# A change to a kernel

A Trainium2 kernel in raw Bass. Each change is traced through the code before it is run; then its result is given, and at the end why.

## The inputs

From the reference program:

~~~python
kernel_name = 'mk_adaln_d1_jaxref_r4_e0b12a'
_drawn_inputs = setup_inputs
def setup_inputs(seed: int=0):
    np.random.seed(seed)
    _w = jnp.asarray
    def _L0_attn_setup():
        import jax, jax.numpy as jnp
        import numpy as np
        key = jax.random.key(seed)
        k1, k2, k3 = jax.random.split(key, 3)
        N, S, D = (8, 512, 256)
        x = jax.random.normal(k1, (N, S, D), dtype=jnp.float32)
        std = np.sqrt(2.0 / D).astype(np.float32)
        w_lhs = jax.random.normal(k2, (1, 1, D), dtype=jnp.float32) * std
        w_rhs = jax.random.normal(k3, (1, 1, D), dtype=jnp.float32) * std
        return {'x': x, 'w_lhs': w_lhs, 'w_rhs': w_rhs}
    _L0_attn_in = _L0_attn_setup()
    def _L0_ffn_setup():
        import jax, jax.numpy as jnp
        import numpy as np
        HIDDEN = 256
        INTER = 1024
        key = jax.random.key(seed)
        k1, k2, k3, k4, k5 = jax.random.split(key, 5)
        hidden_states = jax.random.normal(k1, (4, 512, HIDDEN), dtype=jnp.float32)
        W1 = jax.random.normal(k2, (HIDDEN, INTER), dtype=jnp.float32) * (1.0 / np.sqrt(HIDDEN))
        b1 = jax.random.normal(k3, (INTER,), dtype=jnp.float32) * 0.02
        W2 = jax.random.normal(k4, (INTER, HIDDEN), dtype=jnp.float32) * (1.0 / np.sqrt(INTER))
        b2 = jax.random.normal(k5, (HIDDEN,), dtype=jnp.float32) * 0.02
        return {'hidden_states': hidden_states, 'W1': W1, 'b1': b1, 'W2': W2, 'b2': b2}
    _L0_ffn_in = _L0_ffn_setup()
    _L0_c = _w((lambda *s: np.random.randn(*s).astype(np.float32) * 0.05)(8, 256))
    _L0_wmod = _w((lambda *s: np.random.randn(*s).astype(np.float32) * 0.05)(256, 6 * 256) * 256 ** (-0.5))
    _d = {'L0_attn_x': _L0_attn_in['x'], 'L0_attn_w_lhs': _L0_attn_in['w_lhs'], 'L0_attn_w_rhs': _L0_attn_in['w_rhs'], 'L0_ffn_W1': _L0_ffn_in['W1'], 'L0_ffn_b1': _L0_ffn_in['b1'], 'L0_ffn_W2': _L0_ffn_in['W2'], 'L0_ffn_b2': _L0_ffn_in['b2'], 'L0_c': _L0_c, 'L0_wmod': _L0_wmod}
    _x0 = _d['L0_attn_x']
    _d['L0_attn_x'] = jax.random.normal(jax.random.fold_in(jax.random.key(seed), 1), (8, 1024, 256), dtype=_x0.dtype)
    del _x0
    return _d
def setup_inputs(seed=0):
    import zlib
    import numpy as np
    out = dict(_drawn_inputs(seed))
    spreads = {}
    factors = {'L0_attn_w_lhs': 8.0, 'L0_attn_w_rhs': 8.0, 'L0_ffn_b1': 8.0, 'L0_ffn_b2': 8.0}
    for name, (base, spread) in spreads.items():
        noise = np.random.default_rng([zlib.crc32(name.encode()), seed]).standard_normal(out[name].shape)
        drawn = base * np.exp(spread * noise) if base else spread * noise
        out[name] = jnp.asarray(drawn.astype(out[name].dtype))
    for name, factor in factors.items():
        out[name] = (out[name] * factor).astype(out[name].dtype)
    return out
~~~

## The kernel

This version passes the check below. Parts that the changes do not touch are left out, as marked.

~~~python
from contextlib import ExitStack
import concourse.bass as bass
from concourse import mybir
F32 = mybir.dt.float32
F32R = mybir.dt.float32r
ALU = mybir.AluOpType
ACT = mybir.ActivationFunctionType
AX = mybir.AxisListType
P = 128
EPS = 1e-5
BEFORE_STEPS = {
    "pe": """
        MA.0+ T0.0+ MF.1+ MF.0+ SA.0+ T0.1+
    """,
    "act": """
        MA.0+ T0.0+ T0.1+
    """,
    "dve": """
        L1.0+ SI.0+ N0.0+ L1.1+ T0.0+ N0.1+ T0.1+
    """,
    "pool": """
        L1.0+ N0.0+ L1.1+ N0.1+
    """,
    "sp": """
    """,
}
FIRST_STEPS = {
    "pe": """
        MF.2 MF.3 SC.0 SC.1 MD.0 SC.2 SC.3 SC.4 SC.5 MB.0 SC.6 SC.7 AU.0 AU.1 AV.0 WR.0 AV.1 MB.1 AV.2 AV.3 AV.4
        AV.5 AV.6 AV.7 TP.0
    """,
    "act": """
        WS.0 N1.0+ EU.0 EU.1 EU.2 EX.0 MC.0 EU.3 L1.0+ EX.1 EX.2 TH.0+ EX.3 N1.1+ EX.4 EX.5 RL.0+ EX.6 N2.0
        EX.7 TH.1+ RL.1+ T2.0
    """,
    "dve": """
        MF.0 WQ.0 SC.0 SC.1 L1.0+ SC.2 GA.0 SC.3 BH.0+ SC.4 SC.5 SU.0 SU.1 SC.6 SC.7 SU.2 SB.0 SB.1 SU.3 SB.2
        L1.1+ AV.0 SB.3 SB.4 AV.1 AV.2 BH.1+ SB.5 AV.3 TH.0+ SB.6 AV.4 SB.7 XG.0 AV.5 AV.6 TH.1+ AV.7 XG.1
        T2.0 VO.0
    """,
    "pool": """
        L1.0+ WS.0 XC.0 WQ.0 L1.1+ XC.1 XC.2 XC.3 L2.0 L2.1
    """,
    "sp": """
        GB.0 SH.0+ AM.0 XT.1+ RH.0+ SH.1+ RH.1+ X0.0+
    """,
}
SECOND_STEPS = {
    "pe": """
        SC.0 SC.1 F.0- SC.2 F.1- SC.3 F.2- SC.4 SC.5 G.0- F.3- F.4- SC.6 F.5- G.1- G.2- SC.7 F.6- G.3- F.7-
        G.4- G.5- G.6- G.7- F.8- F.9- F.10- G.8- F.11- AV.0 AV.1 F.12- F.13- G.9- AV.2 G.10- G.11- F.14- AV.3
        F.15- AV.4 AV.5 G.12- G.13- AV.6 AV.7 G.14- G.15-
    """,
    "act": """
        N2.1- VN.0 F.0- F.1- V.0 F.2- VN.1 F.3- T2.1- F.4- N1.0+ F.5- F.6- V.1 F.7- L1.0+ MP.0 F.8- F.9- EX.0
        SM.0 EX.1 SM.1 F.10- EX.2 F.11- N1.1+ EX.3 SM.2 TH.0+ F.12- MP.1 SM.3 F.13- EX.4 SM.4 EX.5 SM.5 TH.1+
        N2.0 EX.6 SM.6 EX.7 SM.7 F.14- F.15- MC.0 RL.0+ RL.1+ T2.0
    """,
    "dve": """
        SC.0 XG.2- B2.1- SC.1 XG.3- VL.0 SC.2 SC.3 ST.0 V.0 QT.0 SC.4 ST.1 VL.1 L1.0+ SC.5 ST.2 ST.3 T2.1-
        SC.6 SC.7 QT.1 MX.0 V.1 BH.0+ VP.0+ OUT.0- SB.0 SB.1 L1.1+ SB.2 SM.0 SM.1 SB.3 MX.1 MX.2 AV.0 AV.1
        SM.2 BH.1+ AV.2 XG.0 SB.4 SB.5 SM.3 TH.0+ SM.4 AV.3 SB.6 SM.5 AV.4 SB.7 B2.0 AV.5 SM.6 TH.1+ SM.7 AV.6
        AV.7 XG.1 OUT.1- T2.0
    """,
    "pool": """
        F.0- F.1- F.2- F.3- L1.0+ XC.0 F.4- XC.1 F.5- F.6- F.7- F.8- XC.2 F.9- L1.1+ F.10- F.11- L2.0 F.12-
# ... lines 67 to 73 left out
STEPS = {
# ... lines 75 to 99 left out
LAST_STEPS = {
# ... lines 101 to 124 left out
AFTER_STEPS = {
# ... lines 126 to 142 left out
class Phase:
    def __init__(self, orders, which, turn_base):
        suffixes = {"-": "prev", "+": "next"}
        self.steps = {}
        for engine, order in orders.items():
            self.steps[engine] = []
            for step in order.split():
                if suffixes.get(step[-1], "this") in which:
                    kind, number = step.rstrip("+-").split(".")
                    self.steps[engine].append((kind, int(number)))
        self.has = which
        self.turn_base = turn_base
        self.turns = [step for step in self.steps["dve"] if step[0] in ("TH", "T2")]
    def turn(self, b, kind, n):
        return self.turn_base(b) + self.turns.index((kind, n))
def phases(NB):
    made = {}
    def add(name, which, turn_base, steps):
        made[name] = Phase(steps, which, turn_base)
        return len(made[name].turns)
# ... lines 163 to 170 left out
def block_kernel(nc, x, w_lhs, w_rhs, W1, b1, W2, b2, cT, wmod, out):
    NB, ROWS, D = x.shape
    FF = W1.shape[1]
    T = ROWS // P
    DK = D // P
    FT = FF // P
    HR = ROWS // 2
    HT = T // 2
    QP = 32
    Q = P // QP
    RING = 3
    VW = D + 2
    VP = D + 4
    assert T == 8 and DK == 2 and FT == 8 and HR == 512 and NB >= 4
    NF = 2 * FT
    first_col = [P * j for j in range(T)]
    first_col[3], first_col[7] = 2 * P, 6 * P
    QCOLS = [(0, 1, 2), (1, 2, 3), (2, 3), (0, 3)]
    UPPER, TURNS = 26, 6
    PACKED = [0, 3, 6, 8]
    MAX_ORDER = [3, 0, 1, 2]
    PH = phases(NB)
    x_rows = x.rearrange("b (h t p) d -> b h p t d", p=P, h=2)
    out_rows = out.rearrange("b (h t p) d -> b h p t d", p=P, h=2)
    mod_rows = nc.dram_tensor("mod_rows", [NB, 4, D], F32, kind="Internal").ap()
    score_blocks = nc.dram_tensor("score_blocks", [2, P, Q * 2 * P], F32, kind="Internal").ap()
    quarter_blocks = nc.dram_tensor("quarter_blocks", [2, P, Q * TURNS * QP], F32, kind="Internal").ap()
    max_rows = nc.dram_tensor("max_rows", [2, P, HT], F32, kind="Internal").ap()
    block_rows = nc.dram_tensor("block_rows", [P, D * HT], F32, kind="Internal").ap()
    with ExitStack() as ctx:
        sb = lambda name, shape, dt=F32: ctx.enter_context(nc.sbuf_tensor(name, shape, dt))
        psum = lambda name, shape: ctx.enter_context(nc.psum_tensor(name, shape, F32))
        sem = lambda name: ctx.enter_context(nc.semaphore(name))
        ident = sb("ident", [P, P])
        W1hi, W1lo = sb("W1hi", [P, DK, FF], F32R), sb("W1lo", [P, DK, FF], F32R)
        W2hi, W2lo = sb("W2hi", [P, FT, D], F32R), sb("W2lo", [P, FT, D], F32R)
# ... lines 207 to 210 left out
        attn_mod, gb_b2, gb_all = sb("attn_mod", [P, 2, D]), sb("gb_b2", [P, D]), sb("gb_all", [P, D])
        S = sb("S", [P, T, ROWS])
# ... lines 213 to 219 left out
        with nc.sbuf_tensor("W1_sb", [P, DK, FF], F32) as W1_sb, nc.sbuf_tensor("W2_sb", [P, FT, D], F32) as W2_sb:
            pass
        with nc.sbuf_tensor("stage", [P, 2, Q, HT, 2, QP], F32) as stage, \
                nc.sbuf_tensor("stage_lr", [P, T, P], F32) as stage_lr, nc.sbuf_tensor("soft", [P, RING, T, P], F32) as soft:
            stage_q = [q.rearrange("p a b -> p (a b)")[:, 0:Q * TURNS * QP] for q in (soft[:, RING - 1], stage_lr[:])]
        Phi, Plo = sb("Phi", [P, RING, T, P], F32R), sb("Plo", [P, RING, T, P], F32R)
        with nc.sbuf_tensor("L_first", [P, DK, ROWS], F32) as L_first, nc.sbuf_tensor("R_first", [P, DK, ROWS], F32) as R_first:
# ... lines 227 to 229 left out
        with nc.sbuf_tensor("V_unsplit", [P, T, 2 * VP], F32) as V_unsplit:
            V_first = V_unsplit[:, :, VP:VP + VW]
        V = sb("V", [P, T, 2 * VP], F32R)
        sb("behind_V", [P, 96])
        x_cur = sb("x_cur", [P, T, D])
        x_mlp = sb("x_mlp", [P, T, D])
        ln_v, ln_t = sb("ln_v", [P, HT, D]), sb("ln_t", [P, HT, D])
# ... lines 237 to 245 left out
        mv2, nm2, rs2 = sb("mv2", [P, T, 2]), sb("nm2", [P, T]), sb("rs2", [P, T])
# ... lines 247 to 265 left out
        col = [psum("col0", [P, HR]), psum("col1", [P, HR])]
# ... lines 267 to 282 left out
        scale_mod_in, shift_mod_in, gb_b2_in, gb_in = sem("scale_mod_in"), sem("shift_mod_in"), sem("gb_b2_in"), sem("gb_in")
# ... lines 284 to 287 left out
        modT_mm, mod_mm, mod_step = sem("modT_mm"), sem("mod_mm"), sem("mod_step")
# ... lines 289 to 301 left out
        blocks_done, blocks_stored, turned, feat_mod = sem("blocks_done"), sem("blocks_stored"), sem("turned"), sem("feat_mod")
# ... lines 303 to 305 left out
        xc_done, xg_done = sem("xc_done"), sem("xg_done")
        ln1_stats, ln1_mv, ln1_eps, ln1_rstd, ln1_done = sem("ln1_stats"), sem("ln1_mv"), sem("ln1_eps"), sem("ln1_rstd"), sem("ln1_done")
        ln1_power, ln2_power = sem("ln1_power"), sem("ln2_power")
        ln2_eps, ln2_rstd, ln2_done = sem("ln2_eps"), sem("ln2_rstd"), sem("ln2_done")
# ... lines 310 to 317 left out
        def wait(eng, semaphore, value):
            if not (isinstance(value, int) and value <= 0):
                eng.wait_ge(semaphore, value)
        def wait_apart(eng, semaphore, value):
            eng.wait_ge(semaphore, value)
            eng.sem_inc(passed, 1)
        def over_batches(eng, part):
            part(-1, PH["before"])
            part(0, PH["first"])
            part(1, PH["second"])
            with eng.Fori(2, NB - 1) as b:
                part(b, PH["middle"])
            part(NB - 1, PH["last"])
            part(NB, PH["after"])
        block = ctx.enter_context(nc.Block())
        @block.sync
        def _(sp):
# ... lines 335 to 351 left out
            def store_blocks(turn):
                sp.wait_ge(blocks_done, turn + 1)
                sp.dma_start(block_rows, blocks[:]).then_inc(blocks_stored, 16)
            def load_turned(turn, without_dma):
                sp.wait_ge(blocks_stored, 16 * (turn - without_dma) + 16)
                for q in range(Q):
                    cols = slice(q * DK * P, (q + 1) * DK * P)
                    sp.dma_start(blocks[q * QP:(q + 1) * QP, :].rearrange("a (i f) -> a i f", i=Q),
                                 block_rows[:, cols].rearrange("(i a) f -> a i f", a=QP)).then_inc(turned, 16)
            def part(b, ph):
                f = b - 1
                for kind, n in ph.steps["sp"]:
# ... lines 364 to 410 left out
                    elif kind == "XT":
                        if n == 1 and ph is not PH["first"]:
                            sp.wait_ge(v_ln, HT * (2 * b + 1))
                        else:
                            sp.wait_ge(blocks_done, ph.turn(b, "TH", 0) + 1 if n == 1 else ph.turn(b, "T2", 1) + 1)
                        sp.dma_start(ln_t[:], x_rows[b + 1, n]).then_inc(ln1_in, 16)
                    elif kind == "X1":
                        sp.wait_ge(xg_done, T // 2 * b)
                        sp.dma_start(x_cur[:, HT:T, :], x_rows[b, 1]).then_inc(x_in[1], 16)
                    elif kind == "X0":
                        sp.wait_ge(xg_done, T // 2 * b + 2)
                        if ph is PH["first"]:
                            sp.wait_ge(ln2_done, 1)
                        sp.dma_start(x_cur[:, 0:HT, :], x_rows[b + 1, 0]).then_inc(x_in[0], 16)
                    elif kind == "O0":
                        sp.wait_ge(out_done, 4 * f + 2)
                        sp.dma_start(out_rows[f, 0], x_mlp[:, 0:HT, :]).then_inc(stored[0], 16)
                    elif kind == "OT":
                        sp.wait_ge(tile_out if n < HT - 1 else last_out, n + 1 if n < HT - 1 else 1)
                        sp.dma_start(out_rows[f, 1][:, n, :], x_mlp[:, HT + n, :]).then_inc(stored[1], 16)
                    elif kind == "O1":
                        if ph is PH["after"]:
# ... lines 433 to 435 left out
                        sp.dma_start(out_rows[f, 1][:, 2 * n:2 * n + 2, :],
                                     x_mlp[:, HT + 2 * n:HT + 2 * n + 2, :]).then_inc(stored[1], 16)
            part(0, PH["first"])
            part(1, PH["second"])
# ... lines 440 to 446 left out
        def _(pe):
            def wmod_part(kk, m, start, width):
                staged, at = (wmod_a, m * D) if m < 2 else (wmod_b, (m - 2) * D)
                return staged[:, kk, at + start:at + start + width]
            def keep_busy(count):
                for _ in range(count):
                    nc.tensor.matmul(score[0][:, 0:P], ident[:], ident[:], start=True, stop=True)
            def modulation_by_feature(part, modT):
                for k in range(DK):
                    for kk in range(DK):
                        last = nc.tensor.matmul(modT[:, k * NB:(k + 1) * NB], wmod_part(kk, part, k * P, P), siluT[:, kk, :],
                                                start=(kk == 0), stop=(kk == DK - 1))
                return last
            def part(b, ph):
                f = b - 1
                def second_layer(i):
# ... lines 463 to 465 left out
                    if i == 0:
                        pe.wait_ge(xg_done, T // 2 * f + T // 2)
                    elif it == 0 and apart:
                        pe.wait_ge(av_read, T * NB)
# ... lines 470 to 484 left out
                for kind, n in ph.steps["pe"]:
# ... lines 486 to 542 left out
                        if it == 0:
                            pe.wait_ge(feat_done, DK * (ph.turn_base(b) + half))
                        pe.wait_ge(col_read, NF * f + n + 1)
                        tile, cols = slice(it * P, (it + 1) * P), slice(half * HR, (half + 1) * HR)
                        for kk in range(DK):
                            nc.tensor.matmul(col[n % 2][:], W1hi[:, kk, tile], h2hi[:, kk, cols], start=(kk == 0), stop=False)
                            nc.tensor.matmul(col[n % 2][:], W1hi[:, kk, tile], h2lo[:, kk, cols], start=False, stop=False)
                            last = nc.tensor.matmul(col[n % 2][:], W1lo[:, kk, tile], h2hi[:, kk, cols], start=False, stop=(kk == DK - 1))
                        last.then_inc(col_done, 1)
                    elif kind == "G":
                        second_layer(n)
                    elif kind == "GT":
                        pe.wait_ge(hid_lo_done, NF * f + NF - 1)
                        pe.wait_ge(hid_hi_done, NF * f + NF)
                        for t in range(HT):
                            o, cols = last_acc[t], slice(t * P, (t + 1) * P)
                            for i in (NF - 2, NF - 1):
                                slot, it = i % RING, i % FT
                                nc.tensor.matmul(o, hid_hi[:, slot, cols], W2hi[:, it, :], start=False, stop=False, skip_group_check=True)
                                nc.tensor.matmul(o, hid_hi[:, slot, cols], W2lo[:, it, :], start=False, stop=False, skip_group_check=True)
                                if i == NF - 1 and t == 0:
                                    pe.wait_ge(last_lo_done, 1)
                                last = nc.tensor.matmul(o, hid_lo[:, slot, cols], W2hi[:, it, :], start=False, stop=(it == FT - 1), skip_group_check=True)
                            last.then_inc(tile_done, 1)
                    elif kind == "MA":
                        pe.wait_ge(pool_const, 2)
                        keep_busy(16)
                        pe.wait_ge(silu_step, 1)
                        pe.wait_ge(wmod_a_in, 16)
                        for at, m in enumerate((1, 0)):
                            last = modulation_by_feature(m, mod_a_ps[:, at * DK * NB:(at + 1) * DK * NB])
                            if at == 0:
                                keep_busy(1)
                        last.then_inc(modT_mm, 1)
                        keep_busy(1)
                    elif kind == "T0":
                        pe.wait_ge(v_first[n], HT)
                        if n == 1:
                            pe.wait_ge(modT_ready, 2)
                        for kk in range(DK):
                            for t in range(HT):
                                last = nc.tensor.transpose(featT_ps[n][kk][:, t * P:(t + 1) * P], V_first[:, n * HT + t, kk * P:(kk + 1) * P], ident[:])
                            last.then_inc(featT_done, 1)
                        if n == 0:
                            keep_busy(3)
                    elif kind == "SA":
                        pe.wait_ge(l_ready, DK)
                        pe.wait_ge(r_ready, DK)
                        for kk in range(DK):
                            nc.tensor.matmul(score[0][:, 0:HR], L_first[:, kk, 0:P], R_first[:, kk, 0:HR], start=(kk == 0), stop=(kk == DK - 1))
                    elif kind == "MF":
# ... lines 594 to 597 left out
                        if n == 3:
                            last.then_inc(modT_mm, 1)
                    elif kind == "MD":
                        pe.wait_ge(row_cols_ready, 1)
                        nc.tensor.transpose(by_batch_ps, row_cols, ident[:]).then_inc(mod_mm, 1)
                    elif kind == "WR":
                        pe.wait_ge(w_ready, 2)
# ... lines 605 to 610 left out
                    elif kind == "TP":
                        pe.wait_ge(ln2_done, 1)
                        for kk in range(DK):
                            for t in range(HT):
                                last = nc.tensor.transpose(first_turn[kk][:, t * P:(t + 1) * P], ln_t[:, t, kk * P:(kk + 1) * P], ident[:])
                            last.then_inc(featT_done if kk == 0 else blocks_done, 1)
                    elif kind == "AU":
                        if n == 0:
# ... lines 619 to 640 left out
                            nc.tensor.matmul(o, Phi[:, slot, t, :], V[:, t, 0:VW], start=(t == 0), stop=False)
                            nc.tensor.matmul(o[:, 0:D], Phi[:, slot, t, :], V[:, t, VP:VP + D], start=False, stop=False)
                        pe.wait_ge(plo_done, T * (b - 1) + n + 1)
                        for t in range(T):
                            last = nc.tensor.matmul(o, Plo[:, slot, t, :], V[:, t, VP:VP + VW], start=False, stop=(t == T - 1))
                        last.then_inc(av_done, 1)
            over_batches(pe, part)
        @block.scalar
        def _(act):
            act.wait_ge(c_in, 16)
            nc.scalar.activation(sig, cT_sb, ACT.Exp, scale=-1.0).then_inc(sig_step, 1)
            act.sem_inc(col_read, 2)
            def part(b, ph):
                f = b - 1
                for kind, n in ph.steps["act"]:
                    if kind == "F":
                        act.wait_ge(col_done, NF * f + n + 1)
                        if n >= 2:
                            act.wait_ge(hid_lo_done, NF * f + n - 1)
                        nc.scalar.activation(hid[:, n % 2, :], col[n % 2][:], ACT.Relu, bias=b1T[:, n % FT:n % FT + 1]).then_inc(col_read, 1)
                        act.wait_ge(col_read, NF * f + n + 3)
                        if n >= RING:
                            act.wait_ge(acc_done, NF * f + n - RING + 1)
                        nc.scalar.activation(hid_hi[:, n % RING, :], hid[:, n % 2, :], ACT.Copy).then_inc(hid_hi_done, 1)
                    elif kind in ("TH", "T2"):
                        mod = mod_a if kind == "TH" else mod_b
                        if kind == "TH":
                            act.wait_ge(mod_a_ready, b + 1)
                        else:
                            act.wait_ge(mod_b_ready, (b if n == 0 else f) + 1)
                        turn, cols = ph.turn(b, kind, n), slice(n * HR, (n + 1) * HR)
                        by_tensor = ph is PH["first"] and kind == "T2"
                        if not by_tensor:
                            act.wait_ge(turned, 16 * Q * (turn if ph is PH["first"] else turn - 1) + 16 * Q)
                        for kk in range(DK):
                            wait(act, feat_done, DK * turn + kk - 1)
                            rows, feature = featT[:, kk, :].rearrange("p (t i r) -> p t i r", t=HT, r=QP), by_feature[:, kk]
                            if by_tensor:
                                rows, feature = featT[:, kk, :], first_turn[kk]
                                act.wait_ge(featT_done if kk == 0 else blocks_done, 2 * DK + 1 if kk == 0 else turn + 1)
                            nc.scalar.activation(rows, feature, ACT.Identity, scale=mod[:, kk:kk + 1],
                                                 bias=mod[:, DK + kk:DK + kk + 1]).then_inc(feat_mod, 1)
                            act.wait_ge(feat_mod, DK * turn + kk + 1)
                            if kind == "TH":
                                if n == 0 and kk == 0:
                                    act.wait_ge(scores_done, T * b + T)
                                if ph is PH["first"] and n == 0 and kk == 0:
                                    act.wait_ge(roots_ready, 2)
                                nc.scalar.activation(Lhi[:, kk, cols], featT[:, kk, :], ACT.Copy, scale=root[:, kk:kk + 1])
                                nc.scalar.activation(Rhi[:, kk, cols], featT[:, kk, :], ACT.Copy, scale=root_r[:, kk:kk + 1]).then_inc(feat_hi, 1)
                            else:
                                nc.scalar.activation(h2hi[:, kk, cols], featT[:, kk, :], ACT.Copy).then_inc(feat_hi, 1)
                    elif kind == "MP":
                        act.wait_ge(scores_read, T * b + HT * (n + 1))
                        act.wait_ge(max_loaded, 16 * (2 * b + n - 1))
                        nc.scalar.activation(max_ps[:, n * HR:(n + 1) * HR].rearrange("p (a r) -> p a r", a=HT), max_in[n].rearrange("p (r a) -> p a r", a=HT), ACT.Copy).then_inc(max_done, 1)
                    elif kind == "RL":
                        cols = slice(n * HR, (n + 1) * HR)
                        for kk in range(DK):
                            act.wait_ge(feat_done, DK * ph.turn(b, "TH", n) + kk + 1)
                            nc.scalar.activation(Rlo[:, kk, cols], Llo[:, kk, cols].bitcast(F32), ACT.Copy, scale=sign_r[:, kk:kk + 1]).then_inc(right_lo, 1)
                    elif kind == "WS":
                        act.wait_ge(bias_in, 32)
                        act.wait_ge(w_in, 32)
                        nc.scalar.activation(W1hi[:], W1_sb[:], ACT.Copy).then_inc(w_hi_ready, 1)
                        nc.scalar.activation(W2hi[:], W2_sb[:], ACT.Copy).then_inc(w_hi_ready, 1)
                    elif kind == "L1" and n == 0:
                        nc.scalar.activation(mod_a[:], mod_cols[:, b + 1, 0:2 * DK], ACT.Copy).then_inc(mod_a_ready, 1)
                    elif kind == "MA":
                        act.wait_ge(modT_mm, 1)
                        modT = mod_a_ps.rearrange("p (n b) -> p b n", b=NB)
                        nc.scalar.activation(mod_cols[:, :, 0:DK], modT[:, :, 0:DK], ACT.Identity, bias=1.0).then_inc(modT_ready, 1)
# ... lines 713 to 731 left out
                    elif kind == "VN":
# ... lines 733 to 735 left out
                        for t in range(HT):
                            i = n * HT + t
                            nc.scalar.activation(ln_v[:, t, :], x_cur[:, i, :], ACT.Identity, scale=rs1[:, i:i + 1], bias=nb1[:, i:i + 1]).then_inc(v_mean, 1)
                    elif kind == "V":
                        act.wait_ge(v_ln, HT * (2 * b + n - 1))
# ... lines 741 to 767 left out
                    elif kind == "N2":
                        batch = b if n == 0 else f
                        if n == 1:
                            act.wait_ge(blocks_done, ph.turn_base(b))
                        elif "next" in ph.has:
                            act.wait_ge(blocks_done, ph.turn(b, "TH", 1) + 1)
                        else:
                            act.wait_ge(blocks_done, ph.turn(b, "T2", 1) + 1)
                        act.wait_ge(ln2_rstd, 2 * batch + n + 1)
                        for t in range(HT):
                            i = n * HT + t
                            last = nc.scalar.activation(ln_t[:, t, :], x_cur[:, i, :], ACT.Identity, scale=rs2[:, i:i + 1], bias=nb2[:, i:i + 1])
                        last.then_inc(ln2_done, 1)
            over_batches(act, part)
        @block.vector
        def _(dve):
            V_ = nc.vector
# ... lines 785 to 789 left out
            def silu():
                dve.wait_ge(sig_step, 1)
                V_.tensor_scalar(sig1, sig, 1.0, None, ALU.add).then_inc(sig_step, 1)
                dve.wait_ge(sig_step, 2)
                V_.reciprocal(sig2, sig1).then_inc(sig_step, 1)
                dve.wait_ge(sig_step, 3)
                V_.tensor_tensor(siluT, cT_sb, sig2, ALU.mult).then_inc(silu_step, 1)
            def modulation_by_feature(first, modT):
                modT = modT.rearrange("p (n b) -> p b n", b=NB)
                for n in range(2):
                    V_.tensor_scalar(mod_cols[:, :, (first + n) * DK:(first + n + 1) * DK], modT[:, :, n * DK:(n + 1) * DK],
                                     1.0 - n, None, ALU.add).then_inc(modT_ready, 1)
            def gates():
                g = mod_b_ps[:, 2 * DK * NB:4 * DK * NB].rearrange("p (m k b) -> p m k b", m=2, k=DK)
# ... lines 804 to 811 left out
                ga, gb = mags[:, 0, :, :], out[:, 2, :, :]
                V_.scalar_tensor_tensor(ga, signs[:, 0, :, :], -1.0, ga, ALU.add, ALU.mult).then_inc(mod_step, 1)
                V_.scalar_tensor_tensor(gb, signs[:, 1, :, :], -1.0, mags[:, 1, :, :], ALU.add, ALU.mult).then_inc(mod_step, 1)
                dve.wait_ge(mod_step, 6)
                mod = mod_cols[:].rearrange("p b (n k) -> p n k b", k=DK)
                V_.tensor_tensor(out[:, 0, :, :], mod[:, 0, :, :], ga, ALU.mult)
                V_.tensor_tensor(out[:, 1, :, :], mod[:, 1, :, :], ga, ALU.mult)
                V_.tensor_tensor(out[:, 3, :, :], gb, b2T[:].unsqueeze(2).broadcast_to([P, DK, NB]), ALU.mult).then_inc(row_cols_ready, 1)
            def part(b, ph):
                f = b - 1
                for kind, n in ph.steps["dve"]:
                    if kind == "SC":
                        if ph is PH["first"] and n == 7:
                            dve.wait_ge(modT_mm, 1)
                        dve.wait_ge(scores_done, T * b + n + 1)
                        if ph is PH["first"]:
# ... lines 828 to 844 left out
                    elif kind == "SU":
                        if n == 0:
                            dve.wait_ge(max_done, 1)
                        tile, most = S[:, 0:HT, n * P:(n + 1) * P], first_max[0][:, n * P:(n + 1) * P].unsqueeze(1)
                        V_.tensor_tensor(tile, tile, most.broadcast_to([P, HT, P]), ALU.subtract).then_inc(sub_upper, 1)
                    elif kind == "SB" and ph is PH["first"]:
                        if n == 0:
# ... lines 852 to 855 left out
                        tile, most = S[:, rows, n * P:(n + 1) * P], first_max[n // HT][:, n % HT * P:(n % HT + 1) * P].unsqueeze(1)
                        V_.tensor_tensor(tile, tile, most.broadcast_to(list(tile.shape)), ALU.subtract).then_inc(sub_done, 1)
                    elif kind == "SB":
                        tile, h, t = soft[:, n % RING, :, :], n // HT, n % HT
# ... lines 860 to 875 left out
                        if h == 0:
                            dve.wait_ge(scores_turned[n // 2], 16 * Q * b)
                            V_.tensor_tensor(by_quarter(tile[:, HT:T]), lower[:, n // 2, :, :, n % 2, :].rearrange("p u v r -> p v u r"),
                                             by_quarter(most.broadcast_to([P, HT, P])), ALU.subtract).then_inc(sub_done, 1)
                        else:
                            V_.tensor_tensor(tile[:, 0:HT], s_upper[:, :, t, :], most.broadcast_to([P, HT, P]), ALU.subtract).then_inc(sub_done, 1)
                    elif kind == "ST":
                        dve.wait_ge(scores_read, T * b + n + 1)
# ... lines 884 to 912 left out
                    elif kind == "AV":
# ... lines 914 to 923 left out
                        if ph is PH["first"]:
                            V_.tensor_tensor(x_cur[:, n, :], product, x_cur[:, n, :], ALU.add).then_inc(av_read, 1)
                        else:
                            V_.scalar_tensor_tensor(x_cur[:, n, :], product, inv_sum[:], x_cur[:, n, :], ALU.mult, ALU.add).then_inc(av_read, 1)
                        dve.wait_ge(av_read, e)
                        V_.bn_stats(stats[:, n % HT, :], x_cur[:, n, :]).then_inc(x2_stats, 1)
                        wait_apart(dve, x2_stats, e)
                        V_.bn_aggr(mv2[:, n, :], stats[:, n % HT, :]).then_inc(x2_mv, 1)
                    elif kind == "MF":
                        dve.wait_ge(modT_mm, 2)
                        dve.wait_ge(bias_in, 32)
                        modulation_by_feature(2, mod_b_ps)
# ... lines 936 to 954 left out
                    elif kind == "N0":
                        dve.wait_ge(ln1_rstd, n + 1)
                        for i in range(n * HT, n * HT + 2):
                            V_.tensor_scalar(V_first[:, i, 0:D], x_cur[:, i, :], nm1[:, i:i + 1], rs1[:, i:i + 1], ALU.add, ALU.mult).then_inc(v_first[n], 1)
                    elif kind == "T0":
                        cols = slice(n * HR, (n + 1) * HR)
                        if n == 0:
                            dve.wait_ge(modT_ready, 2)
                            dve.wait_ge(scale_in, 32)
                            V_.tensor_tensor(mod_r[:].rearrange("p (n k) -> p n k", k=DK), mod_cols[:, 0, 0:2 * DK].rearrange("p (n k) -> p n k", k=DK),
                                             wr[:].unsqueeze(1).broadcast_to([P, 2, DK]), ALU.mult).then_inc(mod_r_ready, 1)
                            dve.wait_ge(mod_r_ready, 1)
                        for kk in (1, 0):
# ... lines 968 to 970 left out
                            V_.tensor_scalar(R_first[:, kk, cols], featT_ps[n][kk], mod_r[:, kk:kk + 1], mod_r[:, DK + kk:DK + kk + 1],
                                             ALU.mult, ALU.add).then_inc(r_ready, 1)
                    elif kind == "V":
                        tiles = slice(n * HT, (n + 1) * HT)
                        dve.wait_ge(v_hi, 2 * b + n - 1)
                        V_.tensor_tensor(V[:, tiles, 0:D], ln_v[:], V[:, tiles, VP:VP + D].bitcast(F32), ALU.subtract).then_inc(v_done, 1)
                    elif kind in ("BH", "B2"):
# ... lines 978 to 980 left out
                        else:
                            turn = ph.turn(b, "T2", n)
                            dve.wait_ge(ln2_done, 2 * (b if n == 0 else f) + n + 1)
                        wait(dve, feat_mod, DK * turn)
                        chunks = ln_t[:].rearrange("p t (k q r) -> p k t q r", k=DK, r=QP)
                        V_.transpose(by_chunk[:, 0], chunks[:, 0])
                        V_.transpose(by_chunk[:, 1], chunks[:, 1]).then_inc(blocks_done, 1)
                    elif kind in ("TH", "T2"):
                        turn, cols = ph.turn(b, kind, n), slice(n * HR, (n + 1) * HR)
                        for kk in range(DK):
                            dve.wait_ge(feat_hi, DK * turn + kk + 1)
                            if kind == "TH":
                                V_.scalar_tensor_tensor(Llo[:, kk, cols], featT[:, kk, :], root[:, kk:kk + 1],
# ... lines 994 to 1001 left out
                    elif kind == "OT":
# ... lines 1003 to 1005 left out
                        dve.wait_ge(tile_mul, HT)
                        V_.tensor_tensor(x_mlp[:, T - 1, :], ln_v[:, HT - 1, :], x_mlp[:, T - 1, :], ALU.add).then_inc(last_out, 1)
                    elif kind == "OUT":
                        if n == 0:
                            dve.wait_ge(gb_in, 16 * b)
                            dve.wait_ge(xg_done, T // 2 * b)
                        for a in range(2):
                            if a == 0:
# ... lines 1014 to 1019 left out
                            dve.wait_ge(acc_mul, 4 * f + 2 * n + a + 1)
                            V_.tensor_tensor(x_mlp[:, tiles, :], acc[:, a, :, :], x_mlp[:, tiles, :], ALU.add).then_inc(out_done, 1)
                    elif kind == "VL":
                        if n == 0:
                            dve.wait_ge(scale_mod_in, 16 * (b + 1))
                        dve.wait_ge(v_mean, HT * (b + n))
                        V_.tensor_tensor(ln_v[:], ln_v[:], attn_mod[:, 0:1, :].broadcast_to([P, HT, D]), ALU.mult).then_inc(v_ln, HT)
                    elif kind == "WQ":
                        dve.wait_ge(scale_in, 32)
                        for m, w in enumerate((wl, wr)):
                            V_.tensor_scalar(w_sign[:, m, :], w[:], 0.0, 2.0, ALU.is_ge, ALU.mult).then_inc(w_step, 1)
                            V_.tensor_scalar(w_abs[:, m, :], w[:], -1.0, None, ALU.mult).then_inc(w_step, 1)
                        dve.wait_ge(w_step, 4)
                        for m, w in enumerate((wl, wr)):
                            V_.tensor_tensor(w_abs[:, m, :], w_abs[:, m, :], w[:], ALU.max).then_inc(w_abs_ready, 1)
                        V_.tensor_scalar(w_sign[:, 0, :], w_sign[:, 0, :], -1.0, None, ALU.add).then_inc(w_step, 1)
                        dve.wait_ge(w_step, 5)
                        V_.scalar_tensor_tensor(sign_r[:], w_sign[:, 1, :], -1.0, w_sign[:, 0, :], ALU.add, ALU.mult).then_inc(w_abs_ready, 1)
                    elif kind == "VP":
                        dve.wait_ge(ln1_done, 2 * b + 1)
                        dve.wait_ge(v_done, 2 * b)
                        dve.wait_ge(scale_mod_in, 16 * (b + 2))
                        V_.tensor_tensor(ln_v[:], ln_t[:], attn_mod[:, 0:1, :].broadcast_to([P, HT, D]), ALU.mult).then_inc(v_ln, HT)
                    elif kind == "VO":
                        for half in range(2):
                            V_.memset(V[:, :, half * VP + D:half * VP + D + 1].bitcast(F32), 1.0)
                            V_.memset(V[:, :, half * VP + D + 1:half * VP + VW].bitcast(F32), 0.0)
                    elif kind == "XG":
                        batch = b if n < 2 else f
                        if n in (0, 2):
                            wait(dve, stored[n // 2], 16 * batch if n == 0 else 32 * batch + 16)
                            dve.wait_ge(gb_b2_in, 16 * (batch + 1))
                        V_.tensor_tensor(x_mlp[:, 2 * n:2 * n + 2, :], x_cur[:, 2 * n:2 * n + 2, :],
                                        gb_b2[:].unsqueeze(1).broadcast_to([P, 2, D]), ALU.add).then_inc(xg_done, 1)
            over_batches(dve, part)
        @block.gpsimd
        def _(pool):
            G = nc.gpsimd
            G.memset(ident[:], 0.0).then_inc(pool_const, 1)
            pool.wait_ge(pool_const, 1)
            G.affine_select(out=ident[:], in_=ident[:], compare_op=ALU.not_equal, fill=1.0, base=0,
                            pattern=[[-1, P]], channel_multiplier=1).then_inc(pool_const, 1)
            pool.wait_ge(const_ready, 1)
            def statistics(mv, nm, rs, nb, h, eps_done, power_done, rstd_done, count):
                tiles = slice(h * HT, (h + 1) * HT)
                G.tensor_scalar(nm[:, tiles], mv[:, tiles, 0], -1.0, 0.0, ALU.mult, ALU.add)
                G.tensor_scalar(var_eps[:], mv[:, tiles, 1], 1.0, EPS, ALU.mult, ALU.add).then_inc(eps_done, 1)
                pool.wait_ge(eps_done, count)
                G.tensor_tensor(rs[:, tiles], var_eps[:], half_power[:], ALU.pow).then_inc(power_done, 1)
                pool.wait_ge(power_done, count)
                G.tensor_tensor(nb[:, tiles], nm[:, tiles], rs[:, tiles], ALU.mult).then_inc(rstd_done, 1)
            def part(b, ph):
                f = b - 1
                for kind, n in ph.steps["pool"]:
                    if kind == "F":
                        pool.wait_ge(hid_hi_done, NF * f + n + 1)
                        G.tensor_tensor(hid_lo[:, n % RING, :], hid[:, n % 2, :], hid_hi[:, n % RING, :].bitcast(F32),
                                        ALU.subtract).then_inc(hid_lo_done, 1)
                    elif kind == "OT":
                        for t in range(HT - 1):
                            pool.wait_ge(tile_mul, t + 1)
                            G.tensor_tensor(x_mlp[:, HT + t, :], ln_v[:, t, :], x_mlp[:, HT + t, :], ALU.add).then_inc(tile_out, 1)
                    elif kind == "L1":
                        if "prev" in ph.has:
                            wait_apart(pool, v_ln, HT * (2 * b + n - 1))
                        wait_apart(pool, ln1_mv, HT * (2 * b + 3 + n))
                        statistics(mv1, nm1, rs1, nb1, n, ln1_eps, ln1_power, ln1_rstd, 2 * b + 3 + n)
                    elif kind == "L2":
                        wait_apart(pool, x2_mv, T * b + HT * (n + 1))
                        statistics(mv2, nm2, rs2, nb2, n, ln2_eps, ln2_power, ln2_rstd, 2 * b + n + 1)
                    elif kind == "N0":
                        pool.wait_ge(ln1_rstd, n + 1)
                        for i in range(n * HT + 2, (n + 1) * HT):
                            G.tensor_scalar(V_first[:, i, 0:D], x_cur[:, i, :], nm1[:, i:i + 1], rs1[:, i:i + 1], ALU.add, ALU.mult).then_inc(v_first[n], 1)
                    elif kind == "WQ":
                        pool.wait_ge(w_abs_ready, 3)
                        G.tensor_tensor(w_root[:], w_abs[:], root_power[:], ALU.pow).then_inc(w_power, 1)
                        pool.wait_ge(w_power, 1)
                        G.tensor_tensor(root[:], w_root[:, 0, :], w_root[:, 1, :], ALU.mult).then_inc(roots_ready, 1)
                        pool.wait_ge(roots_ready, 1)
                        G.tensor_tensor(root_r[:], root[:], sign_r[:], ALU.mult).then_inc(roots_ready, 1)
                    elif kind == "WS":
                        for i, (lo, hi, both) in enumerate(((W1lo, W1hi, W1_sb[:]), (W2lo, W2hi, W2_sb[:]))):
                            pool.wait_ge(w_hi_ready, i + 1)
                            chunk = lo.shape[1] // 2
                            for c in range(0, lo.shape[1], chunk):
                                for half in range(2):
                                    cols = slice(half * lo.shape[2] // 2, (half + 1) * lo.shape[2] // 2)
                                    last = G.tensor_tensor(lo[:, c:c + chunk, cols], both[:, c:c + chunk, cols], hi[:, c:c + chunk, cols].bitcast(F32), ALU.subtract)
                            last.then_inc(w_ready, 1)
                    elif kind == "XC":
                        if n == 0:
                            pool.wait_ge(shift_mod_in, 16 * (b + 1))
                        pair = x_cur[:, 2 * n:2 * n + 2, :]
                        if ph is PH["first"]:
                            pool.wait_ge(v_first[n // 2], HT)
                        else:
                            if n == 0 and ph is not PH["second"]:
                                pool.wait_ge(x_in[0], 16 * (b + 1))
                            pool.wait_ge(v_ln, HT * (2 * b + n // 2 - 1))
                        G.tensor_tensor(pair, pair, attn_mod[:, 1:2, :].broadcast_to([P, 2, D]), ALU.add).then_inc(xc_done, 1)
            over_batches(pool, part)
def kernel(L0_attn_x, L0_attn_w_lhs, L0_attn_w_rhs, L0_ffn_W1, L0_ffn_b1, L0_ffn_W2, L0_ffn_b2, L0_c, L0_wmod):
    import numpy as np
    import concourse.bacc as bacc
    from concourse.bass_utils import run_bass_kernel_spmd
    def by_feature(v):
        return np.ascontiguousarray(np.asarray(v).reshape(-1, P).T)
    arrays = {
        "x": np.ascontiguousarray(L0_attn_x),
        "w_lhs": by_feature(L0_attn_w_lhs),
        "w_rhs": by_feature(L0_attn_w_rhs),
        "W1": np.ascontiguousarray(L0_ffn_W1),
        "b1": by_feature(L0_ffn_b1),
        "W2": np.ascontiguousarray(L0_ffn_W2),
        "b2": by_feature(L0_ffn_b2),
        "cT": np.ascontiguousarray(np.asarray(L0_c).T),
        "wmod": np.ascontiguousarray(L0_wmod),
    }
    nc = bacc.Bacc("TRN2", target_bir_lowering=False, num_devices=1)
    args = [nc.dram_tensor(name, a.shape, mybir.dt.from_np(a.dtype), kind="ExternalInput").ap() for name, a in arrays.items()]
    out = nc.dram_tensor("out", arrays["x"].shape, F32, kind="ExternalOutput").ap()
    block_kernel(nc, *args, out)
    result = run_bass_kernel_spmd(nc, [arrays], core_ids=[0])
    return result.results[0]["out"]
~~~

## The check

Each version is built for the chip and then run in the instruction-level simulator with its race detector on. The run must end, and the outputs must be finite and agree with the reference within bounds. A version can fail by a data race, a semaphore race, a deadlock, NaN or inf, wrong values, a read of memory that it has not written, or a refusal by the build. The simulator fills memory that was never written with NaN and refuses most reads of bytes that still belong to an earlier tile. The race detector takes semaphore waits and drains, with what follows from them, as order. Queue order serves between TensorE's matmuls and transposes, except in the row-tile case below; on another engine it does not order a compute instruction's write after an earlier compute instruction's read, whatever the distance. It also counts as data races, when nothing orders them, two engines on one PSUM bank and 32-partition quadrant, reads included; two matmuls from different row tiles of one tiling mode into one bank and quadrant; and two Pool instructions in which different Q7 cores both read or both write the same 16 partitions, the cores being counted from each operand's start partition. A wait on an engine's compute instruction covers its earlier compute instructions. Most reads of SBUF or PSUM bytes last written under another tensor's name are refused, padding included.

## Change 1, to the kernel above

~~~diff
--- before.py
+++ after.py
@@ -30,16 +30,16 @@
         AV.5 AV.6 AV.7 TP.0
     """,
     "act": """
-        WS.0 N1.0+ EU.0 EU.1 EU.2 EX.0 MC.0 EU.3 L1.0+ EX.1 EX.2 TH.0+ EX.3 N1.1+ EX.4 EX.5 RL.0+ EX.6 N2.0
-        EX.7 TH.1+ RL.1+ T2.0
+        WS.0 N1.0+ EU.0 EU.1 EU.2 EX.0 MC.0 EU.3 L1.0+ EX.1 EX.2 TH.0+ EX.3 N1.1+ EX.4 EX.5 RL.0+ EX.6 TK.0+
+        EX.7 TK.1+ RL.1+ T2.0
     """,
     "dve": """
         MF.0 WQ.0 SC.0 SC.1 L1.0+ SC.2 GA.0 SC.3 BH.0+ SC.4 SC.5 SU.0 SU.1 SC.6 SC.7 SU.2 SB.0 SB.1 SU.3 SB.2
-        L1.1+ AV.0 SB.3 SB.4 AV.1 AV.2 BH.1+ SB.5 AV.3 TH.0+ SB.6 AV.4 SB.7 XG.0 AV.5 AV.6 TH.1+ AV.7 XG.1
+        L1.1+ AV.0 SB.3 SB.4 AV.1 AV.2 BH.1+ SB.5 AV.3 TH.0+ SB.6 AV.4 SB.7 AV.5 TH.1+ AV.6 AV.7 XG.1
         T2.0 VO.0
     """,
     "pool": """
-        L1.0+ WS.0 XC.0 WQ.0 L1.1+ XC.1 XC.2 XC.3 L2.0 L2.1
+        L1.0+ WS.0 XC.0 WQ.0 L1.1+ XC.1 XC.2 XC.3 L2.0 N2.0 XG.0 L2.1
     """,
     "sp": """
         GB.0 SH.0+ AM.0 XT.1+ RH.0+ SH.1+ RH.1+ X0.0+
@@ -662,7 +662,10 @@
                         if n >= RING:
                             act.wait_ge(acc_done, NF * f + n - RING + 1)
                         nc.scalar.activation(hid_hi[:, n % RING, :], hid[:, n % 2, :], ACT.Copy).then_inc(hid_hi_done, 1)
-                    elif kind in ("TH", "T2"):
+                    elif kind in ("TH", "T2", "TK"):
+                        chunks = (n,) if kind == "TK" else range(DK)
+                        if kind == "TK":
+                            kind, n = "TH", 1
                         mod = mod_a if kind == "TH" else mod_b
                         if kind == "TH":
                             act.wait_ge(mod_a_ready, b + 1)
@@ -672,7 +675,7 @@
                         by_tensor = ph is PH["first"] and kind == "T2"
                         if not by_tensor:
                             act.wait_ge(turned, 16 * Q * (turn if ph is PH["first"] else turn - 1) + 16 * Q)
-                        for kk in range(DK):
+                        for kk in chunks:
                             wait(act, feat_done, DK * turn + kk - 1)
                             rows, feature = featT[:, kk, :].rearrange("p (t i r) -> p t i r", t=HT, r=QP), by_feature[:, kk]
                             if by_tensor:
@@ -1118,6 +1121,16 @@
                                 pool.wait_ge(x_in[0], 16 * (b + 1))
                             pool.wait_ge(v_ln, HT * (2 * b + n // 2 - 1))
                         G.tensor_tensor(pair, pair, attn_mod[:, 1:2, :].broadcast_to([P, 2, D]), ALU.add).then_inc(xc_done, 1)
+                    elif kind == "N2":
+                        pool.wait_ge(ln2_rstd, 1)
+                        pool.wait_ge(blocks_done, ph.turn(b, "TH", 1) + 1)
+                        for t in range(HT):
+                            last = G.tensor_scalar(ln_t[:, t, :], x_cur[:, t, :], nm2[:, t:t + 1], rs2[:, t:t + 1], ALU.add, ALU.mult)
+                        last.then_inc(ln2_done, 1)
+                    elif kind == "XG":
+                        pool.wait_ge(modT_mm, 2)
+                        pool.wait_ge(gb_b2_in, 16)
+                        G.tensor_tensor(x_mlp[:, 0:2, :], x_cur[:, 0:2, :], gb_b2[:].unsqueeze(1).broadcast_to([P, 2, D]), ALU.add).then_inc(xg_done, 1)
             over_batches(pool, part)
 def kernel(L0_attn_x, L0_attn_w_lhs, L0_attn_w_rhs, L0_ffn_W1, L0_ffn_b1, L0_ffn_W2, L0_ffn_b2, L0_c, L0_wmod):
     import numpy as np
~~~

### Trace

1. The hunks, in order.
 - `FIRST_STEPS["act"]`: `N2.0` leaves and `TK.0+` stands there; `TH.1+` becomes `TK.1+`. Touches `ln_t`, `featT`, `Lhi`, `Rhi`, `feat_mod`, `feat_hi`, `ln2_done`.
 - `FIRST_STEPS["dve"]`: `XG.0` leaves, `TH.1+` moves one `AV` earlier, `XG.1` stays after `AV.7`. Touches `x_mlp`, `gb_b2`, `xg_done`.
 - `FIRST_STEPS["pool"]`: `N2.0 XG.0` between `L2.0` and `L2.1`.
 - Act branch `TH/T2/TK`: `chunks` is `(n,)` for TK, then `kind, n = "TH", 1`; the loop runs over `chunks`.
 - Pool branches `N2` (writes `ln_t`, increments `ln2_done`) and `XG` (writes `x_mlp[:, 0:2]`, increments `xg_done`).

2. TK on Act. `self.turns` comes from the DVE list and only holds TH and T2, so would `ph.turn(b, kind, n)` fail on "TK"? The rename to `"TH", 1` comes before the call, so the lookup succeeds. Taking the first phase's turn base as 0 (`phases` is partly left out), the turn is 1. TK.0 waits `turned` 16·4·1+64 = 128, `feat_done` 2+0-1 = 1, increments `feat_mod` to 3 and waits for 3, then increments `feat_hi` to 3. TK.1 waits `feat_done` 2 and brings `feat_mod` and `feat_hi` to 4. These are the increments TH.1 made, in the same order. The special waits test `n == 0`, and n is 1. RL.1 waits `feat_done` 3 and 4, which DVE's TH.1 gives after `feat_hi` 3 and 4; both TKs precede RL.1 on Act.

3. Can the new split deadlock against DVE? DVE's TH.1 now stands before AV.6 and needs `feat_hi` 4, so it needs Act's TK.1, which stands after EX.7. EX.7 needs `sub_done` from SB.7, which stands before AV.5 and TH.1 on DVE. Act's TK waits need BH.1 and the turning DMAs, all earlier. No printed wait makes EX.7 depend on AV.6.

4. Pool N2.0. `pool.wait_ge(ln2_rstd, 1)` is met by L2.0 (count 2·0+0+1 = 1) just before it on Pool, whose last instruction covers the writes of `nm2` and `rs2`. `pool.wait_ge(blocks_done, ph.turn(b, "TH", 1) + 1)` is 2, so BH.1, the last reader of the next batch's half in `ln_t`, is done. `x_cur` tiles 0 to 3 were finished before `x2_mv` 4, waited on in L2.0. The arithmetic is (x + nm2)·rs2 with nm2 = -mean, equal to rs2·x + nb2. Operands are SBUF with `[P,1]` scalars, the form Pool's N0 already runs. PE's TP.0 waits `ln2_done` 1, which this now supplies. Act's N2.1- makes the second increment only after `ln2_rstd` 2, from L2.1, which follows N2.0 on Pool. `ln2_done` stays ordered.

5. Could N2 and L2 lock up? N2 needs BH.1 on DVE, which stands after AV.2. L2.1 needs AV.7, and no AV waits on `ln2_done`. T2.0 on DVE needs TP, hence N2.0, with no dependence back from N2.0 to T2.0. No cycle.

6. Pool XG.0. It reads `gb_b2` after `pool.wait_ge(gb_b2_in, 16)`, and writes `x_mlp[:, 0:2]` after `modT_mm` 2. Its `x_cur` tiles 0 and 1 are covered by the `x2_mv` wait. The operands are SBUF and fp32. The access itself is guarded.

7. The waits that left DVE with XG.0. In the DVE branch: `if n in (0, 2): wait(dve, stored[n // 2], ...)` followed by `dve.wait_ge(gb_b2_in, 16 * (batch + 1))`. For XG.0 at b = 0 the first was a wait for 0 and is skipped; the second was a wait for `gb_b2_in` 16. XG.1 has n = 1, so it runs neither and relied on XG.0 ahead of it on the same queue.

 Now DVE goes `... AV.5 TH.1+ AV.6 AV.7 XG.1`, and XG.1 reads `gb_b2[:].unsqueeze(1).broadcast_to([P, 2, D])`. Does anything else on DVE order that read after the DMA that fills `gb_b2`? The candidates among its earlier waits:
 - `modT_mm` and `bias_in` (MF), `scale_in` (WQ), `scores_done` (SC), `feat_hi` (TH), `feat_mod` (BH): none is the `gb_b2` load's semaphore.
 - AV depends on Pool's XC, and XC.0 waits `shift_mod_in`, the semaphore of another transfer. The Trainium skill says that DMAs from one queue are not ordered in completion and that only the full semaphore count, not a partial one, shows that a DMA's data landed.
 - Pool's `gb_b2_in` wait sits in XG.0, after XC.3 and L2.0. For DVE to inherit it, DVE would have to wait before XG.1 on a Pool instruction at or after XG.0. Pool's later work in this phase is XG.0's `xg_done` and L2.1's `ln2_*`; no printed DVE step before XG.1 waits on these. TP and T2.0 come after N2.0, yet T2.0 stands after XG.1 on DVE.

 The AV and SP lines are partly left out, but printed code waits on `gb_b2_in` only in the two XG branches. So XG.1's read of `gb_b2` is unordered with the DMA write of `gb_b2`. The load probably landed long before, so values would come out right by timing, but the happens-before order is gone.

8. `xg_done`, now from two engines. X0 on SP waits for 2, meant as XG.0 on Pool plus XG.1 on DVE. DVE later adds XG.2- and XG.3-. Could XG.1 and XG.2 meet the 2 without XG.0? XG.2 comes after T2.0, VO.0 and the second phase's SC.0; that chain follows Pool's N2.0 through TP, but not XG.0, which is after N2.0. X0's other wait, `ln2_done` 1, also covers N2.0 only. So no printed line orders XG.0 before XG.2, and X0 may overwrite `x_cur[:, 0:HT]` while XG.0 reads it. XG.2's `stored[1]` wait of 16 comes from a left-out increment and might order this, so the finding is weaker than step 7. Waits for 4 (PE's G.0, OUT.0) need all four increments and hold.

9. Weighing. TK, N2.0 and the arithmetic hold. Two orderings were lost: `gb_b2` read by DVE's XG.1 with no wait on its DMA, which exists on every schedule and is executed first, and the ambiguous `xg_done` 2, met later and partly dependent on unseen lines. The forecast is a data race on `gb_b2` between its load and XG.1 in the first phase, with the semaphore race as second choice.

Verdict before the run: it fails with a data race (chance of passing: 5 in 100).

### Result

The version failed with a semaphore race.

~~~text
SemaphoreRace: DVE (I-4369) increments semaphore 172:xg_done from 2 to 3 and is not ordered after SP (I-88)'s wait for it >= 2, which can be met by Pool (I-5446) (incremented it to 1) and also by this update: on hardware the wait may pass after either.
~~~

## Trying a fix

Step 8 found it: SP's wait is X0's for `xg_done` 2, Pool I-5446 is XG.0, DVE I-4369 raising 2 to 3 is XG.2. XG.1 must follow XG.0; waiting there also supplies the `gb_b2` order that step 7 missed, through Pool's own `gb_b2_in` wait.

~~~diff
--- before.py
+++ after.py
@@ -1053,4 +1053,6 @@
                             wait(dve, stored[n // 2], 16 * batch if n == 0 else 32 * batch + 16)
                             dve.wait_ge(gb_b2_in, 16 * (batch + 1))
+                        if ph is PH["first"]:
+                            dve.wait_ge(xg_done, 1)
                         V_.tensor_tensor(x_mlp[:, 2 * n:2 * n + 2, :], x_cur[:, 2 * n:2 * n + 2, :],
                                         gb_b2[:].unsqueeze(1).broadcast_to([P, 2, D]), ALU.add).then_inc(xg_done, 1)
~~~

Only Pool's XG.0 can meet the new wait for 1, since XG.1 follows it. XG.1 then makes 2 and XG.2 comes after both counted increments; the `gb_b2` load is ordered too. XG.0 needs BH.1, AV.3, the modulation matmuls and the load, none printed as needing XG.1, so no deadlock is expected. The remaining risk is a hidden race of N2.0 or TK with left-out lines. Chance of passing: 86 in 100.

The patched version passed the check.

The run confirms that the patched version passes; it was not run on a chip. The patch cures the count. "XG.1 must follow XG.0" is too strong: for the count, only `XG.2` must follow `XG.0`, so a wait for `xg_done` 2 ahead of `XG.2` would do; a wait for 1 there could be met by `XG.1`. The earlier place gives up the overlap of the two steps and carries the `gb_b2_in` order to DVE. No run tested that order alone. Step 7 did not miss it: it reported that no printed wait supplies it.

## Why change 1 failed

The rule comes from the message: an increment that a `>=` wait does not count, and that could meet it in place of one that it counts, has to be ordered after that wait, or after the increments that it counts. Before the change DVE made both counted increments on its own queue, ahead of `XG.2`, so no later one could stand in for either.

A chip is exposed too: if Pool lags, `X0` may overwrite `x_cur[:, 0:HT]` while `XG.0` still reads tiles 0 and 1. No run showed wrong data.

The trace in hindsight. Step 8 reached the cause with its question "Could XG.1 and XG.2 meet the 2 without XG.0?" Step 9 went wrong by ranking it second and "partly dependent on unseen lines". The `stored[1]` wait was allowed to soften it, though no printed line ties that wait to Pool's `XG.0`.

Step 7 is right that printed code waits on `gb_b2_in` only in the two XG branches and that `XG.1` lost the wait. Its "the happens-before order is gone" and step 9's "exists on every schedule" claimed more: both took the absence of a printed wait as proof that nothing else orders the load. The run reports no data race, although `XG.1` executes before `XG.2`. Whether that read was ordered in another way is not settled by the message. In the patched version the wait for `xg_done` supplies that order through Pool, so the doubt is gone.

To carry over. When one of several increments of a semaphore moves to another engine, list for each waiter every increment that it does not count, whichever engine makes it, and check that each is ordered after the wait or after the increments that the wait counts.
